# Slot-attention stage: the drain of the last four groups rewritten as straight-line code on four engines

A Trainium2 kernel in raw Bass, reviewed for correctness before it was run.

## The reference

~~~python
import numpy as np
import jax
import jax.numpy as jnp
def _softmax(x, axis=-1):
    return jax.nn.softmax(x, axis=axis)
def _gelu(x):
    return jax.nn.gelu(x, approximate=True)
def _silu(x):
    return jax.nn.silu(x)
def _sigmoid(x):
    return jax.nn.sigmoid(x)
def _layernorm(x, axis=-1, eps=1e-05):
    m = jnp.mean(x, axis=axis, keepdims=True)
    v = jnp.var(x, axis=axis, keepdims=True)
    return (x - m) / jnp.sqrt(v + eps)
def _scatter_add(tgt, idx, src, axis=0):
    return tgt.at[idx].add(src)
def _segment_sum(src, seg, n):
    return jax.ops.segment_sum(src, seg, n)
kernel_name = 'mk_decoder_postln_d1_seqx_r8_77d78c'
def setup_inputs(seed: int=0):
    np.random.seed(seed)
    _w = jnp.asarray
    def _rec_inputs():
        import jax
        import jax.numpy as jnp
        _rk = jax.random.key(seed)
        x = -9.806e-05 + 1 * jax.random.normal(jax.random.fold_in(_rk, 1), (64, 128, 128), jnp.float32)
        _lenS = 128 - jax.random.randint(jax.random.fold_in(_rk, 7), (64,), 0, max(1, 128 // 4) + 1, jnp.int32)
        _lenS2 = 77 - jax.random.randint(jax.random.fold_in(_rk, 8), (64,), 0, max(1, 77 // 4) + 1, jnp.int32)
        _ctx_1024P = jax.random.normal(jax.random.fold_in(_rk, 11), (64, 16, 128), jnp.float32)
        _ctx_1024c = jax.random.dirichlet(jax.random.fold_in(_rk, 511), 0.3 * jnp.ones((16,), jnp.float32), (64, 77))
        _ctx_1024t = jnp.einsum('bsk,bkd->bsd', _ctx_1024c, _ctx_1024P)
        _ctx_1024t = _ctx_1024t * jax.lax.rsqrt(jnp.mean(jnp.square(_ctx_1024t)) + 1e-12) * 0.953939
        ctx_1024 = -1.52775e-05 + 0.999936 * (_ctx_1024t + 0.3 * jax.random.normal(jax.random.fold_in(_rk, 611), (64, 77, 128), jnp.float32))
        return (x, ctx_1024)
    x, ctx_1024 = _rec_inputs()
    def _L0_attn_setup():
        import jax, jax.numpy as jnp
        import numpy as np
        D_CONV = 4
        DT_RANK = 64
        D_STATE = 16
        def silu(v):
            return v * jax.nn.sigmoid(v)
        key = jax.random.key(seed)
        ks = jax.random.split(key, 10)
        B, L, d_model, d_inner = (2, 256, 128, 256)
        def nrm(k, shape, scale):
            return jax.random.normal(k, shape, dtype=jnp.float32) * scale
        A = jnp.tile(jnp.arange(1, D_STATE + 1, dtype=jnp.float32), (d_inner, 1))
        return {'x': nrm(ks[0], (B, L, d_model), 1.0), 'W_in': nrm(ks[1], (d_model, 2 * d_inner), d_model ** (-0.5)), 'conv_w': nrm(ks[2], (d_inner, D_CONV), D_CONV ** (-0.5)), 'conv_b': nrm(ks[3], (d_inner,), 0.02), 'W_x': nrm(ks[4], (d_inner, DT_RANK + 2 * D_STATE), d_inner ** (-0.5)), 'W_dt': nrm(ks[5], (DT_RANK, d_inner), DT_RANK ** (-0.5)), 'b_dt': nrm(ks[6], (d_inner,), 0.02), 'A_log': jnp.log(A), 'D': jnp.ones((d_inner,), dtype=jnp.float32), 'W_out': nrm(ks[7], (d_inner, d_model), d_inner ** (-0.5))}
    _L0_attn_all = _L0_attn_setup()
    _L0_attn_in = {k: v for k, v in _L0_attn_all.items() if k in ('W_in', 'conv_w', 'conv_b', 'W_x', 'W_dt', 'b_dt', 'A_log', 'D', 'W_out')}
    del _L0_attn_all
    def _L0_xattn_setup():
        import jax, jax.numpy as jnp
        import numpy as np
        D = 128
        NUM_ITERS = 3
        EPS = 1e-06
        SCALE = D ** (-0.5)
        def rmsnorm(x, w, eps=EPS):
            return x * jax.lax.rsqrt(jnp.mean(x * x, axis=-1, keepdims=True) + eps) * w
        def gru_cell(x, h, wih, whh, bih, bhh):
            gx = x @ wih.T + bih
            gh = h @ whh.T + bhh
            xr, xz, xn = jnp.split(gx, 3, axis=-1)
            hr, hz, hn = jnp.split(gh, 3, axis=-1)
            r = jax.nn.sigmoid(xr + hr)
            z = jax.nn.sigmoid(xz + hz)
            n = jnp.tanh(xn + r * hn)
            return (1.0 - z) * n + z * h
        key = jax.random.key(seed)
        ks = jax.random.split(key, 8)
        B, K, M, d = (8, 64, 512, D)
        w_std = d ** (-0.5)
        return {'slots': jax.random.normal(ks[0], (B, K, d), jnp.float32), 'P': jax.random.normal(ks[1], (B, M, d), jnp.float32), 'Wq': jax.random.normal(ks[2], (d, d), jnp.float32) * w_std, 'Wk': jax.random.normal(ks[3], (d, d), jnp.float32) * w_std, 'Wv': jax.random.normal(ks[4], (d, d), jnp.float32) * w_std, 'gru_wih': jax.random.normal(ks[5], (3 * d, d), jnp.float32) * w_std, 'gru_whh': jax.random.normal(ks[6], (3 * d, d), jnp.float32) * w_std, 'gru_bih': jnp.zeros((3 * d,), jnp.float32), 'gru_bhh': jnp.zeros((3 * d,), jnp.float32), 'slot_norm_w': jnp.ones((d,), jnp.float32), 'input_norm_w': jnp.ones((d,), jnp.float32)}
    _L0_xattn_all = _L0_xattn_setup()
    _L0_xattn_in = {k: v for k, v in _L0_xattn_all.items() if k in ('Wq', 'Wk', 'Wv', 'gru_wih', 'gru_whh', 'gru_bih', 'gru_bhh', 'slot_norm_w', 'input_norm_w')}
    del _L0_xattn_all
    def _L0_ffn_setup():
        import jax, jax.numpy as jnp
        import numpy as np
        B, S, H, FFN, E = (2, 256, 128, 512, 8)
        key = jax.random.key(seed)
        k0, k1, k2, k3 = jax.random.split(key, 4)
        return {'hidden_states': jax.random.normal(k0, (B, S, H), dtype=jnp.float32), 'Wr': jax.random.normal(k1, (H, E), dtype=jnp.float32) * 0.02, 'br': jnp.zeros((E,), dtype=jnp.float32), 'W1': jax.random.normal(k2, (E, H, FFN), dtype=jnp.float32) * 0.02, 'W2': jax.random.normal(k3, (E, FFN, H), dtype=jnp.float32) * 0.02}
    _L0_ffn_all = _L0_ffn_setup()
    _L0_ffn_in = {k: v for k, v in _L0_ffn_all.items() if k in ('Wr', 'br', 'W1', 'W2')}
    del _L0_ffn_all
    return {'x': x, 'ctx_1024': ctx_1024, 'L0_attn_W_in': _L0_attn_in['W_in'], 'L0_attn_conv_w': _L0_attn_in['conv_w'], 'L0_attn_conv_b': _L0_attn_in['conv_b'], 'L0_attn_W_x': _L0_attn_in['W_x'], 'L0_attn_W_dt': _L0_attn_in['W_dt'], 'L0_attn_b_dt': _L0_attn_in['b_dt'], 'L0_attn_A_log': _L0_attn_in['A_log'], 'L0_attn_D': _L0_attn_in['D'], 'L0_attn_W_out': _L0_attn_in['W_out'], 'L0_xattn_Wq': _L0_xattn_in['Wq'], 'L0_xattn_Wk': _L0_xattn_in['Wk'], 'L0_xattn_Wv': _L0_xattn_in['Wv'], 'L0_xattn_gru_wih': _L0_xattn_in['gru_wih'], 'L0_xattn_gru_whh': _L0_xattn_in['gru_whh'], 'L0_xattn_gru_bih': _L0_xattn_in['gru_bih'], 'L0_xattn_gru_bhh': _L0_xattn_in['gru_bhh'], 'L0_xattn_slot_norm_w': _L0_xattn_in['slot_norm_w'], 'L0_xattn_input_norm_w': _L0_xattn_in['input_norm_w'], 'L0_ffn_Wr': _L0_ffn_in['Wr'], 'L0_ffn_br': _L0_ffn_in['br'], 'L0_ffn_W1': _L0_ffn_in['W1'], 'L0_ffn_W2': _L0_ffn_in['W2']}
def reference(x, ctx_1024, L0_attn_W_in, L0_attn_conv_w, L0_attn_conv_b, L0_attn_W_x, L0_attn_W_dt, L0_attn_b_dt, L0_attn_A_log, L0_attn_D, L0_attn_W_out, L0_xattn_Wq, L0_xattn_Wk, L0_xattn_Wv, L0_xattn_gru_wih, L0_xattn_gru_whh, L0_xattn_gru_bih, L0_xattn_gru_bhh, L0_xattn_slot_norm_w, L0_xattn_input_norm_w, L0_ffn_Wr, L0_ffn_br, L0_ffn_W1, L0_ffn_W2):
    import jax
    import jax.numpy as jnp
    def _L0_attn_ref(x, W_in, conv_w, conv_b, W_x, W_dt, b_dt, A_log, D, W_out):
        import jax, jax.numpy as jnp
        import numpy as np
        D_CONV = 4
        DT_RANK = 64
        D_STATE = 16
        def silu(v):
            return v * jax.nn.sigmoid(v)
        B, L, _ = x.shape
        d_inner = W_dt.shape[1]
        xz = x @ W_in
        xb, z = jnp.split(xz, 2, axis=-1)
        xp = jnp.pad(xb, ((0, 0), (D_CONV - 1, 0), (0, 0)))
        xc = sum((xp[:, k:k + L, :] * conv_w[:, k] for k in range(D_CONV))) + conv_b
        xb = silu(xc)
        x_dbl = xb @ W_x
        dt_low, Bm, Cm = jnp.split(x_dbl, [DT_RANK, DT_RANK + D_STATE], axis=-1)
        dt = jax.nn.softplus(dt_low @ W_dt + b_dt)
        A = -jnp.exp(A_log)
        def step(h, inp):
            dt_t, B_t, C_t, x_t = inp
            dA = jnp.exp(A * dt_t[..., None])
            h = h * dA + (x_t * dt_t)[..., None] * B_t[:, None, :]
            y = jnp.einsum('bdn,bn->bd', h, C_t)
            return (h, y)
        xs = (dt.swapaxes(0, 1), Bm.swapaxes(0, 1), Cm.swapaxes(0, 1), xb.swapaxes(0, 1))
        h0 = jnp.zeros((B, d_inner, D_STATE), dtype=x.dtype)
        _, ys = jax.lax.scan(step, h0, xs)
        y = ys.swapaxes(0, 1) + xb * D
        out = y * silu(z)
        return out @ W_out
    def _L0_xattn_ref(slots, P, Wq, Wk, Wv, gru_wih, gru_whh, gru_bih, gru_bhh, slot_norm_w, input_norm_w):
        import jax, jax.numpy as jnp
        import numpy as np
        D = 128
        NUM_ITERS = 3
        EPS = 1e-06
        SCALE = D ** (-0.5)
        def rmsnorm(x, w, eps=EPS):
            return x * jax.lax.rsqrt(jnp.mean(x * x, axis=-1, keepdims=True) + eps) * w
        def gru_cell(x, h, wih, whh, bih, bhh):
            gx = x @ wih.T + bih
            gh = h @ whh.T + bhh
            xr, xz, xn = jnp.split(gx, 3, axis=-1)
            hr, hz, hn = jnp.split(gh, 3, axis=-1)
            r = jax.nn.sigmoid(xr + hr)
            z = jax.nn.sigmoid(xz + hz)
            n = jnp.tanh(xn + r * hn)
            return (1.0 - z) * n + z * h
        Pn = rmsnorm(P, input_norm_w)
        k_proj = Pn @ Wk.T
        v_proj = Pn @ Wv.T
        for _ in range(NUM_ITERS):
            sn = rmsnorm(slots, slot_norm_w)
            q_proj = sn @ Wq.T
            scores = jnp.einsum('bkd,bmd->bkm', q_proj, k_proj) * SCALE
            attn = jax.nn.softmax(scores, axis=-2)
            attn = attn / (jnp.sum(attn, axis=-1, keepdims=True) + EPS)
            updates = jnp.einsum('bkm,bmd->bkd', attn, v_proj)
            slots = gru_cell(updates, slots, gru_wih, gru_whh, gru_bih, gru_bhh)
        return slots
    def _L0_ffn_ref(hidden_states, Wr, br, W1, W2):
        import jax, jax.numpy as jnp
        import numpy as np
        B, S, H, FFN, E = (2, 256, 128, 512, 8)
        b, s, h = hidden_states.shape
        x = hidden_states.reshape(-1, h)
        route = jax.nn.sigmoid(x @ Wr + br)
        max_prob = jnp.max(route, axis=1, keepdims=True)
        max_ind = jnp.argmax(route, axis=1)
        out = jnp.zeros_like(x)
        n_experts = Wr.shape[1]
        for e in range(n_experts):
            mask = (max_ind == e)[:, None].astype(x.dtype)
            y = jax.nn.gelu(x @ W1[e], approximate=False) @ W2[e]
            out = out + mask * y
        out = out * max_prob
        return out.reshape(b, s, h)
    x = _layernorm(x + _L0_attn_ref(x, L0_attn_W_in, L0_attn_conv_w, L0_attn_conv_b, L0_attn_W_x, L0_attn_W_dt, L0_attn_b_dt, L0_attn_A_log, L0_attn_D, L0_attn_W_out), axis=-1)
    x = _layernorm(x + _L0_xattn_ref(x, ctx_1024, L0_xattn_Wq, L0_xattn_Wk, L0_xattn_Wv, L0_xattn_gru_wih, L0_xattn_gru_whh, L0_xattn_gru_bih, L0_xattn_gru_bhh, L0_xattn_slot_norm_w, L0_xattn_input_norm_w), axis=-1)
    x = _layernorm(x + _L0_ffn_ref(x, L0_ffn_Wr, L0_ffn_br, L0_ffn_W1, L0_ffn_W2), axis=-1)
    return x
_drawn_inputs = setup_inputs
def setup_inputs(seed=0):
    import zlib
    import numpy as np
    out = dict(_drawn_inputs(seed))
    spreads = {'L0_attn_D': (1.0, 0.2),
     'L0_xattn_gru_bih': (0.0, 0.1),
     'L0_xattn_gru_bhh': (0.0, 0.1),
     'L0_xattn_slot_norm_w': (1.0, 0.6),
     'L0_xattn_input_norm_w': (1.0, 0.2),
     'L0_ffn_br': (0.0, 0.273)}
    factors = {'L0_attn_conv_b': 3.873, 'L0_attn_b_dt': 8.0}
    for name, (base, spread) in spreads.items():
        noise = np.random.default_rng([zlib.crc32(name.encode()), seed]).standard_normal(out[name].shape)
        drawn = base * np.exp(spread * noise) if base else spread * noise
        out[name] = jnp.asarray(drawn.astype(out[name].dtype))
    for name, factor in factors.items():
        out[name] = (out[name] * factor).astype(out[name].dtype)
    return out
~~~

## The kernel before

This version passed the check below.

Parts that the change does not touch are left out, as marked.

~~~python
from contextlib import ExitStack
import concourse.bass as bass
from concourse import mybir
ALU = mybir.AluOpType
ACT = mybir.ActivationFunctionType
F32 = mybir.dt.float32
BF16 = mybir.dt.bfloat16
I32 = mybir.dt.int32
AX_X = mybir.AxisListType.X
P = 128
GB = 4
T = GB * P
HUGE = 1.0e30
LN_EPS = 1e-5
RMS_EPS = 1e-6
ROWS = 256
XROW = P + 2
SPARE = 2048
NOWHERE = 1.0e6
def after(count_per_group, k, g):
    return g * count_per_group + (k + 1)
def need(eng, sem, value):
# ... lines 23 to 28 left out
def places(nc, stage):
    def sb(name, shape, dt=F32):
        return stage.enter_context(nc.sbuf_tensor(name, shape, dt))
    def psum(name, shape, dt=F32):
        return stage.enter_context(nc.psum_tensor(name, shape, dt))
    def sem(name):
        return stage.enter_context(nc.semaphore(name))
    return sb, psum, sem
def build_program(nc, t, out):
    x, ctx_in = t["x"], t["ctx_1024"]
    B, L, D = x.shape
    DI = t["L0_attn_D"].shape[0]
    NS = t["L0_attn_A_log"].shape[1]
    R = t["L0_attn_W_dt"].shape[0]
    C = DI // P
    NG = B // GB
    NT = B * L
    assert L == P and D == P and C == 2 and R + 2 * NS == 96 and T == 512 and NG % 2 == 0
    NE = t["L0_ffn_Wr"].shape[1]
    xs = nc.dram_tensor("sorted_x", [NE * NT + SPARE, XROW], F32).ap()
    with ExitStack() as stack:
        ident = stack.enter_context(nc.sbuf_tensor("ident", [P, P], F32))
        base = stack.enter_context(nc.sbuf_tensor("base", [P, NE], F32))
        base_start = stack.enter_context(nc.sbuf_tensor("base_start", [P, NE], F32))
        e_index = stack.enter_context(nc.sbuf_tensor("e_index", [P, NE], F32))
        scattered = [stack.enter_context(nc.semaphore(f"scattered{k}")) for k in range(2)]
        last_dest = [stack.enter_context(nc.semaphore(f"last_dest{k}")) for k in range(2)]
        last_rows = [stack.enter_context(nc.semaphore(f"last_rows{k}")) for k in range(2)]
        row = [stack.enter_context(nc.sbuf_tensor(f"row{k}", [P, GB, XROW], F32)) for k in range(4)]
        dest_f = [stack.enter_context(nc.sbuf_tensor(f"dest_f{k}", [P, GB], F32)) for k in range(4)]
        dest = [stack.enter_context(nc.sbuf_tensor(f"dest{k}", [P, GB], I32)) for k in range(4)]
        pieces = row, dest_f, dest, scattered, last_dest, last_rows
        NJ = (NT + NE * (ROWS - 1)) // ROWS
        m_half3 = stack.enter_context(nc.sbuf_tensor("m_half3", [P, 2, ROWS // P], F32))
        all_ones = stack.enter_context(nc.sbuf_tensor("all_ones", [P, NE], F32))
        j_index = stack.enter_context(nc.sbuf_tensor("j_index", [P, NJ], F32))
        const3 = stack.enter_context(nc.semaphore("const3"))
        tile_consts = m_half3, all_ones, j_index, const3
        with ExitStack() as first_two:
            M = ctx_in.shape[1]
            x1T = first_two.enter_context(nc.sbuf_tensor("x1T", [P, NT], F32))
            whhT = first_two.enter_context(nc.sbuf_tensor("whhT", [P, 3 * P], F32))
            kq_rows = nc.dram_tensor("kq_rows", [NG, P, GB * M], F32).ap()
            vw_rows = nc.dram_tensor("vw_rows", [NG, GB * M, 3 * P], F32).ap()
            kq_stored = first_two.enter_context(nc.semaphore("kq_stored"))
            vw_stored = first_two.enter_context(nc.semaphore("vw_stored"))
# ... lines 75 to 88 left out
def mamba_stage(nc, t, sb, psum, sem, x1T, ident, made, NG, NS, C, R):
    KW = t["L0_attn_conv_w"].shape[1]
    XW = R + 2 * NS
    U = NS * C
    POOL_FEEDS = [3, 7, 11, 15]
    DVE_FEEDS = [n for n in range(NS) if n not in POOL_FEEDS]
    RING = 4
    DA_RING = 3
    PAIRS = NS // 2
    SLOTS = 4
    M = t["ctx_1024"].shape[1]
    SCALE = float(P) ** -0.5
# ... lines 101 to 144 left out
    bc_dram = nc.dram_tensor("bc_rows", [2, 2, NS, T], F32).ap()
# ... lines 146 to 182 left out
    NW = 9
    MISC_PRE = ["xT", "xb0", "xb1", "dbl", "dt0", "dt1"]
    UNITS = ["P", "K", "V0", "V1", "V2"]
    UNIT_ROWS = [min(P, GB * M - k * P) for k in range(3)]
    PE_UNIT = {5: "P", 9: "K", 13: "V0", 14: "V1", 15: "V2"}
    ACT_UNIT = {6: "P", 10: "K", 14: "V0", 15: "V1"}
    BANK = {"P": 0, "K": 1, "V0": 0, "V1": 0, "V2": 0, "xT": 1, "z0": 1, "xb0": 0, "xb1": 1, "z1": 0, "dbl": 1, "dt0": 0, "dt1": 1, "out": 0, "var": 1}
    ACT_PRE = ["xT", "xb0", "xb1", "dbl", "relu0", "abs0", "relu1", "abs1", "exp", "ln"]
    ACT_TAIL = ["cent", "sq", "lnv", "rstd"]
    POOL_PRE = ["dt", "dtx", "first"]
    PE_SLOT = {0: ["xT"], 1: ["xb0"], 2: ["xb1"], 5: ["dbl"], 7: ["dt0", "dt1"]}
    ACT_SLOT = {1: ["xT"], 4: ["xb0", "xb1"], 6: ["dbl"], 8: ["relu0", "abs0", "relu1", "abs1"], 9: ["exp", "ln"]}
    POOL_SLOT = {10: ["dt"], 11: ["dtx", "first"]}
# ... lines 196 to 300 left out
    def _(pool):
# ... lines 302 to 329 left out
        def group(g, par, first, last):
            for n in range(NS):
# ... lines 332 to 335 left out
                pool.wait_ge(c_loaded[slot], row_value(g, n))
                if first and n == 1:
                    pool.wait_ge(w_scaled, KW)
                if first and n == 2:
                    pool.wait_ge(s_made, 4)
                pool.tensor_tensor(hc[:, n % RING], state[:, n % RING], over_c(c_rows[:, slot, n % 2]), ALU.mult).then_inc(hc_ready, 1)
# ... lines 342 to 344 left out
                if n + RING in POOL_FEEDS:
                    feed(g, par, n + RING)
                elif n + RING - NS in POOL_FEEDS and not last:
                    feed(g + 1, 1 - par, n + RING - NS)
        over_groups(pool, group)
    @blk.scalar
    def _(act):
# ... lines 352 to 359 left out
        def prepare(g, par, name):
            c = int(name[-1]) if name[-1] in "01" else 0
            if name == "xT":
                act.wait_ge(misc_full, misc("xT", g))
# ... lines 364 to 407 left out
        def read_unit(g, name):
# ... lines 409 to 412 left out
            elif name == "K":
                need(act, kq_stored, 16 * g)
                act.activation(kq_out[:], bank[:, 0:GB * M], ACT.Copy, scale=w_slot[:, 0:1]).then_inc(u_read, 1)
            else:
                k = int(name[1])
                need(act, vw_stored, 32 * g)
# ... lines 419 to 448 left out
        def group(g, par, first, last):
            for n in range(NS):
# ... lines 451 to 454 left out
                if n + 2 in DVE_FEEDS:
                    copy_b(g, n + 2)
                elif n + 2 >= NS and not last:
                    copy_b(g + 1, n + 2 - NS)
                if n < NS - 1:
# ... lines 460 to 462 left out
                if not last:
                    for name in ACT_SLOT.get(n, []):
                        prepare(g + 1, 1 - par, name)
                if n == 0 and not first:
                    read_unit(g - 1, "V2")
                if not first and n == 11:
                    centred(g - 1)
                if n == 12:
                    gates(g)
                if not first and n == 14:
                    log_variance(g - 1)
                    root(g - 1)
# ... lines 475 to 482 left out
    def _(dve):
# ... lines 484 to 511 left out
        def scan(g, par, n, c):
            u = n * C + c
            dve.wait_ge(da_ready, after(U, u, g))
            if c == 0 and n in POOL_FEEDS:
                dve.wait_ge(pool_fed, fed_count(POOL_FEEDS, g, n))
            if c == 0 and n in DVE_FEEDS:
                dve.wait_ge(dve_fed, fed_count(DVE_FEEDS, g, n))
            if c == 0:
# ... lines 520 to 522 left out
        def group(g, par, first, last):
            for n in range(NS):
                if n + 1 in DVE_FEEDS:
                    feed(g, par, n + 1)
                elif n == NS - 1 and not last:
                    feed(g + 1, 1 - par, 0)
                scan(g, par, n, 0)
                scan(g, par, n, 1)
                if not first and n == 2:
                    gated(g - 1)
                if not first and n == 15:
                    normed(g - 1)
        over_groups(dve, group)
# ... lines 536 to 538 left out
    def _(pe):
# ... lines 540 to 570 left out
        def fill_z(g, c, last):
            if c == 1:
                if not last:
                    pe.wait_ge(act_pre, apre("abs0", g + 1))
                need(pe, act_tail, atail("sq", g - 1))
            else:
                pe.wait_ge(u_read, unit("K", g))
            pe.matmul(ps_misc[BANK[f"z{c}"]][:], w_in[:, (C + c) * P:(C + c + 1) * P], x_slot(g), start=True, stop=True).then_inc(z_full, 1)
        def project(g, last):
# ... lines 580 to 582 left out
            elif g == NG - 1:
                pe.wait_ge(u_read, unit("V2", g))
            else:
                pe.wait_ge(u_read, unit("P", g + 1))
            bank = ps_misc[BANK["out"]]
# ... lines 588 to 590 left out
        def variance(g):
            pe.wait_ge(act_tail, atail("sq", g))
            if g == NG - 1:
                pe.wait_ge(x1_ready, g)
            else:
                pe.wait_ge(z_gated, after(C, 0, g + 1))
            pe.matmul(ps_misc[BANK["var"]][:], all_one[:], sq[:], start=True, stop=True).then_inc(tail_full, 1)
        def fill_unit(g, name, last):
            bank = ps_misc[BANK[name]]
            if name == "P":
                pe.wait_ge(ctx_loaded, 16 * g + 16)
                if last:
                    pe.wait_ge(u_read, unit("V2", g - 1))
                else:
                    pe.wait_ge(act_pre, apre("xb0", g + 1))
                for b in range(GB):
                    ins = pe.transpose(bank[:, b * M:(b + 1) * M], ctx[:, b], ident[0:M, 0:M])
            elif name == "K":
                pe.wait_ge(u_read, unit("P", g))
                if last:
                    pe.wait_ge(x1_ready, g - 1)
                else:
                    pe.wait_ge(act_pre, apre("abs1", g + 1))
                ins = pe.matmul(bank[:, 0:GB * M], kq_w[:], ctxT[:], start=True, stop=True)
            else:
                k = int(name[1])
                if k == 0:
                    pe.wait_ge(z_gated, after(C, 1, g))
                else:
                    pe.wait_ge(u_read, unit(f"V{k - 1}", g))
                ins = pe.matmul(bank[0:UNIT_ROWS[k], 0:3 * P], ctxT[:, k * P:k * P + UNIT_ROWS[k]], vw_w[:], start=True, stop=True)
# ... lines 622 to 648 left out
        def group(g, par, first, last):
            for n in range(NS):
                if not last:
                    for name in PE_SLOT.get(n, []):
                        fill_misc(g + 1, 1 - par, name)
                if not first and n == 9:
                    project(g - 1, last)
                if n == 11:
                    fill_z(g, 0, last)
                    fill_z(g, 1, last)
                if not first and n == 13:
                    variance(g - 1)
                if n in PE_UNIT:
                    fill_unit(g, PE_UNIT[n], last)
                if n == 0 and not first:
                    add_y(g - 1, 1 - par, NS - 1)
                if n > 0:
# ... lines 666 to 671 left out
ITERS = 3
def slot_stage(nc, t, sb, psum, sem, blk, slot_over, x1T, ident, made, xs, pieces, tile_consts, base, base_start, e_index, NG):
    M = t["ctx_1024"].shape[1]
    NQ = NG // 2
    SCALE = float(P) ** -0.5
    RING = 8
# ... lines 678 to 680 left out
    NE = t["L0_ffn_Wr"].shape[1]
    CAP = (xs.shape[0] - SPARE) // NE
    PER = CAP // (NQ * P)
    assert PER * NQ * P == CAP and SPARE == 2 * PER * P
    xs_pages = xs[0:NE * CAP].rearrange("(e q p r) d -> q p e (r d)", e=NE, q=NQ, p=P)
    xs_spare = xs[NE * CAP:].rearrange("(h p r) d -> p h (r d)", h=2, p=P)
    FOUR = 4
    units = [(q * FOUR + k, j) for q in range(NG // FOUR) for j in range(ITERS) for k in range(FOUR)]
    place_of = {unit: n for n, unit in enumerate(units)}
    N = len(units)
    ROUND = FOUR * ITERS
    ready = {}
    for g in range(NG):
        spread = 2 * (g % FOUR) if g < NG - FOUR - 1 else 5 if g < NG - FOUR else 0
        ready[place_of[g, ITERS - 1] + 3 + spread] = g
    LAST = N + 6
    END = NG - FOUR
    def kept_row(g):
        return g % 2 if g < NG - 2 else 2 + g % 2
    ctx = sb("ctx", [M, 2, GB, P])
    ctx_sq = sb("ctx_sq", [M, 2, GB, P])
    ctx_ss = sb("ctx_ss", [M, 2, GB])
    ctx_r = sb("ctx_r", [M, RING, GB])
    kq = sb("kq", [P, RING, GB * M])
    vw = sb("vw", [M, RING, GB, 3 * P])
    bih = sb("bih", [P, 3])
    bhh = sb("bhh", [P, 3])
    bias = sb("bias", [P, 3])
    ones = sb("ones", [P, P])
    mean_one = sb("mean_one", [P, 1])
    m_half = sb("m_half", [P, GB])
# ... lines 712 to 761 left out
    COUNT_AT = 2 * (P + NE)
    def count_bank(g):
        return ps_u[:, COUNT_AT:] if g < END else ps_r
    MOMENTS = ["stats", "mv"]
    CHOICE = ["top", "less", "cand", "which", "hot", "upto"]
    RANKS = ["based", "base", "chosen", "dest_f"]
    END_LOGITS = ["veps", "scaled", "logits"]
    LOGITS = ["veps", "rstd", "scaled", "logits"]
    LABELS = ["gate", "id", "next_id"]
    MAXIMA = ["s", "mx", "nmx"]
    INVERSE = ["rse", "rser"]
    STATE = ["keep", "mix", "h"]
# ... lines 774 to 831 left out
    def post(n, late):
        g = ready.get(n - late)
        return g if g is not None and g < END else None
    def end(n, late):
        g = ready.get(n - late)
        return g if g is not None and g >= END else None
    def h_in(n):
        g, j = units[n]
        return x1T[:, g * T:(g + 1) * T] if j == 0 else h[g % RING][:]
    def wait_h(eng, n):
        g, j = units[n]
# ... lines 843 to 846 left out
    def root_at(g):
        return g if g < FOUR else (g // FOUR - 1) * ROUND + ITERS * (g % FOUR) + 4
    def ctx_parts(n):
        for g in range(1, NG):
            if n == root_at(g) - (1 if g < FOUR else 2):
                yield g, range(0, 2)
            if n == root_at(g) - 1:
# ... lines 854 to 916 left out
    def _(pool):
# ... lines 918 to 961 left out
        def logits(g):
# ... lines 963 to 970 left out
            pool.tensor_tensor(lg[k][:], lg[k][:], b_r[:].rearrange("p (o e) -> p o e", o=1).broadcast_to([P, GB, NE]), ALU.add).then_inc(logits_made, 1)
        def end_root(g):
            k = g % FOUR
            pool.wait_ge(end_logits, ev(END_LOGITS, "veps", g - END))
            pool.tensor_tensor(rstd2[k][:], rstd2[k][:], m_half[:], ALU.pow).then_inc(end_rooted, 1)
        def normed(g):
            k, m = g % 2, g % FOUR
            hold(pool, scattered[k], 16 * GB * (g // 2), passed2[1])
            for b in range(GB):
                ins = pool.tensor_scalar(row[k][:, b, 0:P], tok[m][:, b, 0:P], mv2[m][:, b, 0:1], rstd2[m][:, b:b + 1], ALU.subtract, ALU.mult)
            ins.then_inc(rows_done, 1)
        def labels(g):
            k = g % 2
            hold(pool, choice_made, ev(CHOICE, "top", g), passed2[1])
            pool.tensor_scalar(row[k][:, :, P], top[g % FOUR][:], 0.5, 0.5, ALU.mult, ALU.add).then_inc(labels_made, 1)
            pool.tensor_copy(row[k][:, :, P + 1], ids[:, k]).then_inc(labels_made, 1)
            hold(pool, labels_made, ev(LABELS, "id", g), passed2[1])
            pool.tensor_scalar_add(ids[:, k], ids[:, k], float(2 * T)).then_inc(labels_made, 1)
        def last_labels(g):
            k, r = g % 2, kept_row(g)
            hold(pool, choice_made, ev(CHOICE, "top", g), passed2[1])
            pool.tensor_scalar(row[r][:, :, P], top[g % FOUR][:], 0.5, 0.5, ALU.mult, ALU.add).then_inc(last_rows[k], 1)
            pool.tensor_copy(row[r][:, :, P + 1], ids[:, k]).then_inc(last_rows[k], 1)
        def scatter(g):
            k, r = g % 2, kept_row(g)
            hold(pool, ranks_made, ev(RANKS, "dest_f", g), passed2[1])
            pool.tensor_copy(dest[r][:], dest_f[r][:]).then_inc(dest_cast, 1)
            hold(pool, padded, (g // 2) * 16 + 16, passed2[1])
            hold(pool, dest_cast, g + 1, passed2[1])
            if g >= END:
                hold(pool, end_rows, g - END + 1, passed2[1])
            if g == NG - 2:
                hold(pool, last_rows[k], 2, passed2[1])
            for b in range(GB):
                pool.indirect_dma_start(xs, bass.IndirectOffsetOnAxis(ap=dest[r][:, b:b + 1], axis=0), row[r][:, b, :], None).then_inc(scattered[k], 16)
        for n in range(LAST):
            if live(n):
                root(n)
            if n == 0:
                root_ctx(0)
            if live(n - 2):
                halve(n - 2)
            g = post(n, 0)
            if g is not None:
                residual(g)
            g = post(n, 6)
            if g is not None:
                scatter(g)
            g = end(n, 3)
            if g is not None:
                labels(g) if g < NG - 2 else last_labels(g)
                if g < NG - 1:
                    scatter(g)
            g = post(n, 4)
            if g is not None:
                normed(g)
            g = post(n, 2)
            if g is not None:
                logits(g)
            g = post(n, 5)
            if g is not None:
                labels(g)
            g = end(n, 1)
            if g is not None:
                end_root(g)
            for g in ctx_roots(n):
                root_ctx(g)
        pool.wait_ge(padded, NQ * 16)
    @blk.scalar
    def _(act):
        def sum_ctx(g, batches):
            k, turn = g % 2, g // 2
            act.wait_ge(ctx_loaded[k], 16 * turn + 16)
            need(act, ctx_root[k], 2 * turn)
            for b in batches:
                act.activation(ctx_sq[:, k, b], ctx[:, k, b], ACT.Square, scale=SCALE, accum_out=ctx_ss[:, k, b:b + 1]).then_inc(ctx_sumsq[k], 1)
        def square(n):
            wait_h(act, n)
            need(act, ssq_full, n - 1)
            act.activation(sq[n % 2][:], h_in(n), ACT.Square).then_inc(squared, 1)
        def copy_scores(n):
            act.wait_ge(scores_full, n + 1)
            act.copy(sc[n % 2][:], ps_s[0:M]).then_inc(scored, 1)
# ... lines 1054 to 1067 left out
        def gate_z(n):
            act.wait_ge(z_full, n + 1)
            need(act, state_made, ev(STATE, "mix", n - 1))
            act.activation(tz[:], ps_z[:], ACT.Tanh, bias=bias[:, 1:2], scale=0.5).then_inc(z_read, 1)
        def gate_new(n):
            act.wait_ge(pre_done, n + 1)
            act.activation(nn[:], pre[:], ACT.Tanh, bias=bih[:, 2:3]).then_inc(new_read, 1)
        def read_u(g, part):
            act.wait_ge(u_full, g + 1)
            need(act, rows_done, g - FOUR + 1)
            bank = ps_u if part == 0 else ps_rs
            act.copy(tok[g % FOUR][:, 2 * part:2 * part + 2].rearrange("p b d -> p (b d)"), bank[:, 0:2 * (P + NE)]).then_inc(u_read, 1)
        def route_tanh(g):
            if g < END:
                act.wait_ge(logits_made, ev(LOGITS, "logits", g))
            else:
                act.wait_ge(end_logits, ev(END_LOGITS, "logits", g - END))
            act.activation(route[g % FOUR][:], lg[g % FOUR][:], ACT.Tanh, scale=0.5).then_inc(routed, 1)
        square(0)
        sum_ctx(0, range(GB))
        act.wait_ge(prep_v, 5)
        act.wait_ge(const2, 18)
        for n in range(LAST):
            if live(n - 3):
                gate_new(n - 3)
            if live(n):
                copy_scores(n)
            g = end(n, 1)
            if g is not None:
                read_u(g, 0)
                read_u(g, 1)
            if live(n - 2):
                gate_hn(n - 2)
                gate_r(n - 2)
            g = end(n, 2)
            if g is not None:
                route_tanh(g)
            if live(n + 1):
                square(n + 1)
            if live(n):
                exps(n)
            g = post(n, 1)
            if g is not None:
                read_u(g, 0)
                read_u(g, 1)
            if live(n - 2):
                gate_z(n - 2)
            g = post(n, 3)
            if g is not None:
                route_tanh(g)
            for g, batches in ctx_parts(n):
                sum_ctx(g, batches)
    @blk.vector
    def _(dve):
        def mean_sq(n):
            dve.wait_ge(ssq_full, n + 1)
            dve.tensor_scalar_add(ms[n % 2][:], ps_r[:, 0:GB], RMS_EPS).then_inc(meaned, 1)
        def maxima(n):
            g, j = units[n]
            p = n % 2
            dve.wait_ge(scored, n + 1)
            dve.wait_ge(spread_full, n + 1)
            dve.tensor_tensor(sc[p][:], sc[p][:], ps_rs[0:M], ALU.mult).then_inc(maxima_made, 1)
            hold(dve, maxima_made, ev(MAXIMA, "s", n), passed2[0])
            dve.reduce_max(mx[p][:], sc[p][:].rearrange("m (b s) -> m b s", b=GB), AX_X).then_inc(maxima_made, 1)
            dve.wait_ge(maxima_made, ev(MAXIMA, "mx", n))
            if j == 0:
                hold(dve, ctx_root[g % 2], 2 * (g // 2) + 2, passed2[0])
# ... lines 1136 to 1146 left out
        def weights(n):
# ... lines 1148 to 1153 left out
            ins.then_inc(weighed, 1)
        def reset(n):
            dve.wait_ge(hn_read, n + 1)
            dve.wait_ge(r_read, n + 1)
            dve.scalar_tensor_tensor(rh[:], tr[:], 1.0, hnb[:], ALU.add, ALU.mult).then_inc(reset_done, 1)
        def new_in(n):
            dve.wait_ge(reset_done, n + 1)
            dve.wait_ge(xn_full, n + 1)
            dve.tensor_tensor(pre[:], rh[:], ps_xn[:], ALU.add).then_inc(pre_done, 1)
        def kept(n):
            dve.wait_ge(z_read, n + 1)
            dve.wait_ge(halved, n + 1)
            dve.scalar_tensor_tensor(keep[:], tz[:], 1.0, half[n % 2][:], ALU.add, ALU.mult).then_inc(state_made, 1)
        def mixed(n):
            dve.wait_ge(new_read, n + 1)
            dve.scalar_tensor_tensor(mix[:], tz[:], 1.0, nn[:], ALU.subtract, ALU.mult).then_inc(state_made, 1)
        def new_h(n):
            g, j = units[n]
            dve.wait_ge(state_made, ev(STATE, "mix", n))
            if j == 0:
                need(dve, summed, g - RING + 1)
            dve.scalar_tensor_tensor(h[g % RING][:], mix[:], -0.5, keep[:], ALU.mult, ALU.add).then_inc(state_made, 1)
        def end_residual(g):
            dve.wait_ge(u_full, g - 1)
            dve.wait_ge(state_made, ev(STATE, "h", place_of[g, ITERS - 1]))
            dve.tensor_tensor(res2[g % 2][:], h[g % RING][:], x1T[:, g * T:(g + 1) * T], ALU.add).then_inc(end_summed, 1)
        def statistics(g):
            k = g % FOUR
            dve.wait_ge(u_read, 2 * g + 2)
# ... lines 1183 to 1191 left out
        def over_b(ap):
            return ap.rearrange("p (o e) -> p o e", o=1).broadcast_to([P, GB, NE])
        def end_veps(g):
            k = g % FOUR
            hold(dve, moments_made, ev(MOMENTS, "mv", g), passed2[0])
            dve.tensor_scalar_add(rstd2[k][:], mv2[k][:, :, 1], LN_EPS).then_inc(end_logits, 1)
        def end_scaled(g):
            k = g % FOUR
            dve.wait_ge(end_rooted, g - END + 1)
            dve.tensor_tensor(lg[k][:], tok[k][:, :, P:], over_e(rstd2[k][:]), ALU.mult).then_inc(end_logits, 1)
            hold(dve, end_logits, ev(END_LOGITS, "scaled", g - END), passed2[0])
            dve.tensor_tensor(lg[k][:], lg[k][:], over_b(b_r[:]), ALU.add).then_inc(end_logits, 1)
        def end_norm(g):
            k, m, r = g % 2, g % FOUR, kept_row(g)
            if g < NG - 2:
                dve.wait_ge(scattered[k], 16 * GB * (g // 2))
# ... lines 1208 to 1210 left out
            if g >= NG - 2:
                dve.wait_ge(end_rows, g - END + 1)
                dve.sem_inc(last_rows[k], 1)
        def highest(g):
            k = g % FOUR
            dve.wait_ge(routed, g + 1)
# ... lines 1217 to 1222 left out
            dve.tensor_reduce(which[k][:], cand[k][:], AX_X, ALU.min).then_inc(choice_made, 1)
        def chosen_expert(g):
            k = g % FOUR
            hold(dve, choice_made, ev(CHOICE, "which", g), passed2[0])
# ... lines 1227 to 1229 left out
            dve.tensor_tensor_scan(upto[k][:].rearrange(flat), carry[:].rearrange(flat), hot[k][:].rearrange(flat), 0.0, ALU.mult, ALU.add).then_inc(choice_made, 1)
        def ranks(g):
            k, n = g % FOUR, NE * GB
            counts = count_bank(g)
# ... lines 1234 to 1237 left out
            dve.tensor_tensor(base[:], base[:], counts[:, n:n + NE], ALU.add).then_inc(ranks_made, 1)
        def destinations(g):
            hold(dve, ranks_made, ev(RANKS, "base", g), passed2[0])
            dve.tensor_tensor(place[g % FOUR][:], place[g % FOUR][:], hot[g % FOUR][:], ALU.mult).then_inc(ranks_made, 1)
            hold(dve, ranks_made, ev(RANKS, "chosen", g), passed2[0])
            if g < NG - 2:
                need(dve, dest_cast, g - 1)
            dve.tensor_reduce(dest_f[kept_row(g)][:], place[g % FOUR][:].rearrange("p e b -> p b e"), AX_X, ALU.add).then_inc(ranks_made, 1)
            if g == NG - 1:
                dve.wait_ge(ranks_made, ev(RANKS, "dest_f", g))
                dve.sem_inc(last_dest[g % 2], 1)
                dve.sem_inc(slot_over, 1)
        dve.wait_ge(w_in_place, 16 * 4)
        dve.tensor_tensor(bias[:, 0:2], bih[:, 0:2], bhh[:, 0:2], ALU.add).then_inc(prep_v, 1)
        dve.wait_ge(prep_v, 1)
        dve.tensor_scalar_mul(bias[:, 0:2], bias[:, 0:2], 0.5).then_inc(prep_v, 1)
        dve.tensor_scalar_mul(bias[:, 2:3], bhh[:, 2:3], 0.5).then_inc(prep_v, 1)
        dve.tensor_copy(w_rows[:, 0:P], ident[:]).then_inc(prep_v, 1)
        dve.wait_ge(prep_pe, 1)
        dve.scalar_tensor_tensor(w_rows[:, P:], ps_u[:, 0:NE], -1.0 / P, w_r[:], ALU.mult, ALU.add).then_inc(prep_v, 1)
        dve.wait_ge(const2, 18)
        for n in range(LAST):
            if live(n):
                mean_sq(n)
            g = post(n, 2)
            if g is not None:
                statistics(g)
            if live(n - 3):
                kept(n - 3)
                mixed(n - 3)
                new_h(n - 3)
            g = end(n, 0)
            if g is not None:
                end_residual(g)
            if live(n - 1):
                denominators(n - 1)
            if live(n):
                maxima(n)
            if live(n - 2):
                reset(n - 2)
            if live(n - 1):
                weights(n - 1)
            g = post(n, 5)
            if g is not None:
                ranks(g)
                destinations(g)
            g = post(n, 4)
            if g is not None:
                highest(g)
                chosen_expert(g)
            g = end(n, 1)
            if g is not None:
                statistics(g)
                end_veps(g)
            if live(n - 2):
                new_in(n - 2)
            if live(n):
                normaliser(n)
            g = end(n, 2)
            if g is not None:
                highest(g)
                chosen_expert(g)
            g = end(n, 1)
            if g is not None:
                end_scaled(g)
                end_norm(g)
            g = end(n, 2)
            if g is not None:
                ranks(g)
                destinations(g)
    @blk.tensor
    def _(pe):
        made_u = [0]
        made_counts = [0]
        def make_u(g, n):
            k = g % 2
            need(pe, u_read, 2 * made_u[0])
            need(pe, ranks_made, ev(RANKS, "base", min(made_counts[0], END) - 1))
            pe.wait_ge(maxima_made, ev(MAXIMA, "s", min(n, N - 1)))
            if g < END:
                pe.wait_ge(summed, g + 1)
            else:
                pe.wait_ge(end_summed, g - END + 1)
            for b in range(GB):
                at_col = (b % 2) * (P + NE)
                bank = ps_u if b < 2 else ps_rs
                ins = pe.matmul(bank[:, at_col:at_col + P + NE], res2[k][:, b * P:(b + 1) * P], w_rows[:], start=True, stop=True)
            ins.then_inc(u_full, 1)
            made_u[0] += 1
        def count(g):
            k, n = g % FOUR, NE * GB
            counts = count_bank(g)
            if g < END:
                need(pe, u_read, 2 * made_u[0])
            else:
                need(pe, r_read, N)
                need(pe, ranks_made, ev(RANKS, "base", g - 1))
# ... lines 1335 to 1379 left out
        def gate_x(n, k, bank, full, adds):
            g, j = units[n]
            if j == 0 and k == 0:
                pe.wait_ge(vw_loaded[g % RING], 16 * (g // RING) + 16)
            pe.wait_ge(weighed, n + 1)
            for b in range(GB):
                ins = pe.matmul(bank[:, b * P:(b + 1) * P], vw[:, g % RING, b, k * P:(k + 1) * P], at[n % 2][:, b * P:(b + 1) * P],
                                start=not adds, stop=not adds or b == GB - 1, skip_group_check=True)
            ins.then_inc(full, 1)
        pe.wait_ge(const2, 2)
        ssq(0)
        scores(0)
        pe.wait_ge(const2, 18)
        pe.wait_ge(w_in_place, 16 * 4)
        pe.matmul(ps_u[:, 0:NE], ones[:], w_r[:], start=True, stop=True).then_inc(prep_pe, 1)
        for n in range(LAST):
            if live(n - 2):
                gate_hn(n - 2)
                pe.wait_ge(meaned, min(n + 1, N))
                gate_h(n - 2, 0, ps_r, r_read)
                gate_x(n - 2, 0, ps_r, r_full, True)
            g = post(n, 5)
            if g is not None:
                count(g)
            if live(n - 1):
                den(n - 1)
            if live(n):
                root_spread(n)
            if live(n - 2):
                gate_h(n - 2, 1, ps_z, z_read)
            if live(n - 1):
                den_spread(n - 1)
            g = post(n, 1)
            if g is not None:
                if g == 0:
                    pe.wait_ge(prep_v, 5)
                make_u(g, n)
            if live(n - 2):
                gate_x(n - 2, 1, ps_z, z_full, True)
                need(pe, pre_done, n - 2)
                gate_x(n - 2, 2, ps_xn, xn_full, False)
            g = end(n, 0)
            if g is not None:
                make_u(g, n)
            g = end(n, 2)
            if g is not None:
                count(g)
            if live(n + 1):
                ssq(n + 1)
                scores(n + 1)
def expert_stage(nc, t, sb, psum, sem, blk, slot_over, ident, xs, pieces, tile_consts, base, base_start, e_index, out):
    NE = t["L0_ffn_Wr"].shape[1]
    FF = t["L0_ffn_W1"].shape[2]
    FC = FF // P
    B = out.shape[0]
    NQ = B // (2 * GB)
    NT = B * P
    NJ = (NT + NE * (ROWS - 1)) // ROWS
    HALVES = ROWS // P
    NBUF = 6
    PEEL = 9
    row, dest_f, dest, scattered, last_dest, last_rows = pieces
    m_half3, all_ones, j_index, const3 = tile_consts
    row, dest_f, dest = row[2:], dest_f[2:], dest[2:]
    assert NBUF % 2 == 0 and (NJ - PEEL) % NBUF == 0 and PEEL % 2 == 1 and PEEL >= NBUF and FC == 4
    w1 = sb("w1", [P, NBUF, FF])
    w2 = sb("w2", [P, NBUF, FC, P])
# ... lines 1447 to 1488 left out
    N_STEPS = 15
    AHEAD = 3
# ... lines 1491 to 1500 left out
    def earlier(buf, turn, back):
        return (buf - back) % NBUF, turn if buf >= back else turn - 1
    def within(j, back):
        return not isinstance(j, int) or back <= j < NJ + back
    def width(j):
        return min(2, NJ - j) if isinstance(j, int) else 2
    @blk.sync
    def _(sp):
# ... lines 1509 to 1528 left out
    def _(pool):
# ... lines 1530 to 1545 left out
        def tile(j, buf, turn, half):
            if buf % 2 == 0 and within(j, 4):
                root(j - 4, earlier(buf, turn, 4)[0], half - 2)
            if within(j, 6):
# ... lines 1550 to 1576 left out
    def _(dve):
# ... lines 1578 to 1633 left out
        def tile(j, buf, turn, half):
            if within(j, 0):
                column(j, buf)
            if buf % 2 and within(j, 5):
                shift(j - 5, earlier(buf, turn, 5)[0], half - 2)
            if within(j, 3):
                last, last_turn = earlier(buf, turn, 3)
                gated(j - 3, last, last_turn)
                moments(j - 3, last)
            if buf % 2 == 0 and within(j, 4):
                variances(j - 4, earlier(buf, turn, 4)[0], half - 2)
        over_tiles(dve, tile, 5)
# ... lines 1646 to 1681 left out
_INS = ['x', 'ctx_1024', 'L0_attn_W_in', 'L0_attn_conv_w', 'L0_attn_conv_b', 'L0_attn_W_x', 'L0_attn_W_dt',
# ... lines 1683 to 1685 left out
def kernel(**inputs):
# ... lines 1687 to 1692 left out
    for name in _INS:
        a = np.ascontiguousarray(inputs[name])
        arrays[f"in_{name}"] = a
        tensors[name] = nc.dram_tensor(f"in_{name}", a.shape, mb.dt.from_np(a.dtype), kind="ExternalInput").ap()
    out = nc.dram_tensor("out_x", OUT_SHAPE, F32, kind="ExternalOutput").ap()
# ... lines 1698 to 1700 left out
OUT_SHAPE = (64, 128, 128)
~~~

## The change

The shared software-pipelined loop of the slot stage ran to `N + 6`, and the last four groups passed through it in lockstep. The change stops each engine's loop about when its recurrent work ends and writes out the remaining work in a hand-chosen order. Vector work of neighbouring groups is interleaved so that less time goes to waiting for ScalarE, TensorE and GpSimd. `scatter` is split into `destined` and the DMA issues, so that the late `end_root` calls can run between halves of a scatter.

~~~diff
--- before.py
+++ after.py
@@ -692,9 +692,8 @@
     ready = {}
     for g in range(NG):
         spread = 2 * (g % FOUR) if g < NG - FOUR - 1 else 5 if g < NG - FOUR else 0
         ready[place_of[g, ITERS - 1] + 3 + spread] = g
-    LAST = N + 6
     END = NG - FOUR
     def kept_row(g):
         return g % 2 if g < NG - 2 else 2 + g % 2
     ctx = sb("ctx", [M, 2, GB, P])
@@ -990,9 +989,9 @@
             k, r = g % 2, kept_row(g)
             hold(pool, choice_made, ev(CHOICE, "top", g), passed2[1])
             pool.tensor_scalar(row[r][:, :, P], top[g % FOUR][:], 0.5, 0.5, ALU.mult, ALU.add).then_inc(last_rows[k], 1)
             pool.tensor_copy(row[r][:, :, P + 1], ids[:, k]).then_inc(last_rows[k], 1)
-        def scatter(g):
+        def destined(g):
             k, r = g % 2, kept_row(g)
             hold(pool, ranks_made, ev(RANKS, "dest_f", g), passed2[1])
             pool.tensor_copy(dest[r][:], dest_f[r][:]).then_inc(dest_cast, 1)
             hold(pool, padded, (g // 2) * 16 + 16, passed2[1])
@@ -1000,11 +999,13 @@
             if g >= END:
                 hold(pool, end_rows, g - END + 1, passed2[1])
             if g == NG - 2:
                 hold(pool, last_rows[k], 2, passed2[1])
-            for b in range(GB):
+        def scatter(g, batches):
+            k, r = g % 2, kept_row(g)
+            for b in batches:
                 pool.indirect_dma_start(xs, bass.IndirectOffsetOnAxis(ap=dest[r][:, b:b + 1], axis=0), row[r][:, b, :], None).then_inc(scattered[k], 16)
-        for n in range(LAST):
+        for n in range(N + 2):
             if live(n):
                 root(n)
             if n == 0:
                 root_ctx(0)
@@ -1014,14 +1015,10 @@
             if g is not None:
                 residual(g)
             g = post(n, 6)
             if g is not None:
-                scatter(g)
-            g = end(n, 3)
-            if g is not None:
-                labels(g) if g < NG - 2 else last_labels(g)
-                if g < NG - 1:
-                    scatter(g)
+                destined(g)
+                scatter(g, range(GB))
             g = post(n, 4)
             if g is not None:
                 normed(g)
             g = post(n, 2)
@@ -1034,8 +1031,22 @@
             if g is not None:
                 end_root(g)
             for g in ctx_roots(n):
                 root_ctx(g)
+        labels(END)
+        destined(END)
+        scatter(END, range(2))
+        end_root(END + 2)
+        scatter(END, range(2, GB))
+        labels(END + 1)
+        destined(END + 1)
+        scatter(END + 1, range(2))
+        end_root(END + 3)
+        scatter(END + 1, range(2, GB))
+        last_labels(END + 2)
+        destined(END + 2)
+        scatter(END + 2, range(GB))
+        last_labels(END + 3)
         pool.wait_ge(padded, NQ * 16)
     @blk.scalar
     def _(act):
         def sum_ctx(g, batches):
@@ -1086,9 +1097,9 @@
         square(0)
         sum_ctx(0, range(GB))
         act.wait_ge(prep_v, 5)
         act.wait_ge(const2, 18)
-        for n in range(LAST):
+        for n in range(N + 2):
             if live(n - 3):
                 gate_new(n - 3)
             if live(n):
                 copy_scores(n)
@@ -1116,8 +1127,16 @@
             if g is not None:
                 route_tanh(g)
             for g, batches in ctx_parts(n):
                 sum_ctx(g, batches)
+        gate_new(N - 1)
+        read_u(END + 2, 0)
+        read_u(END + 2, 1)
+        route_tanh(END + 1)
+        read_u(END + 3, 0)
+        read_u(END + 3, 1)
+        route_tanh(END + 2)
+        route_tanh(END + 3)
     @blk.vector
     def _(dve):
         def mean_sq(n):
             dve.wait_ge(ssq_full, n + 1)
@@ -1255,9 +1274,9 @@
         dve.tensor_copy(w_rows[:, 0:P], ident[:]).then_inc(prep_v, 1)
         dve.wait_ge(prep_pe, 1)
         dve.scalar_tensor_tensor(w_rows[:, P:], ps_u[:, 0:NE], -1.0 / P, w_r[:], ALU.mult, ALU.add).then_inc(prep_v, 1)
         dve.wait_ge(const2, 18)
-        for n in range(LAST):
+        for n in range(N + 1):
             if live(n):
                 mean_sq(n)
             g = post(n, 2)
             if g is not None:
@@ -1292,20 +1311,50 @@
             if live(n - 2):
                 new_in(n - 2)
             if live(n):
                 normaliser(n)
-            g = end(n, 2)
-            if g is not None:
-                highest(g)
-                chosen_expert(g)
             g = end(n, 1)
             if g is not None:
                 end_scaled(g)
                 end_norm(g)
-            g = end(n, 2)
-            if g is not None:
-                ranks(g)
-                destinations(g)
+        highest(END)
+        chosen_expert(END)
+        kept(N - 2)
+        mixed(N - 2)
+        new_h(N - 2)
+        end_residual(END + 2)
+        reset(N - 1)
+        statistics(END + 1)
+        end_veps(END + 1)
+        new_in(N - 1)
+        ranks(END)
+        destinations(END)
+        kept(N - 1)
+        end_scaled(END + 1)
+        mixed(N - 1)
+        new_h(N - 1)
+        end_residual(END + 3)
+        highest(END + 1)
+        chosen_expert(END + 1)
+        statistics(END + 2)
+        end_veps(END + 2)
+        end_norm(END + 1)
+        ranks(END + 1)
+        destinations(END + 1)
+        end_scaled(END + 2)
+        statistics(END + 3)
+        end_veps(END + 3)
+        highest(END + 2)
+        chosen_expert(END + 2)
+        end_norm(END + 2)
+        end_scaled(END + 3)
+        ranks(END + 2)
+        destinations(END + 2)
+        highest(END + 3)
+        chosen_expert(END + 3)
+        end_norm(END + 3)
+        ranks(END + 3)
+        destinations(END + 3)
     @blk.tensor
     def _(pe):
         made_u = [0]
         made_counts = [0]
@@ -1391,9 +1440,9 @@
         scores(0)
         pe.wait_ge(const2, 18)
         pe.wait_ge(w_in_place, 16 * 4)
         pe.matmul(ps_u[:, 0:NE], ones[:], w_r[:], start=True, stop=True).then_inc(prep_pe, 1)
-        for n in range(LAST):
+        for n in range(N + 2):
             if live(n - 2):
                 gate_hn(n - 2)
                 pe.wait_ge(meaned, min(n + 1, N))
                 gate_h(n - 2, 0, ps_r, r_read)
@@ -1418,16 +1467,19 @@
                 gate_x(n - 2, 1, ps_z, z_full, True)
                 need(pe, pre_done, n - 2)
                 gate_x(n - 2, 2, ps_xn, xn_full, False)
             g = end(n, 0)
-            if g is not None:
+            if g is not None and g < END + 2:
                 make_u(g, n)
-            g = end(n, 2)
-            if g is not None:
-                count(g)
             if live(n + 1):
                 ssq(n + 1)
                 scores(n + 1)
+        count(END)
+        make_u(END + 2, N - 1)
+        make_u(END + 3, N - 1)
+        count(END + 1)
+        count(END + 2)
+        count(END + 3)
 def expert_stage(nc, t, sb, psum, sem, blk, slot_over, ident, xs, pieces, tile_consts, base, base_start, e_index, out):
     NE = t["L0_ffn_Wr"].shape[1]
     FF = t["L0_ffn_W1"].shape[2]
     FC = FF // P
~~~

## The check

The check is the build for the chip, then a run in the instruction-level simulator with its race detector on. The run must end, and the outputs must be finite and agree with the reference within bounds. The ways it can end:

A. it passes
B. a data race: two accesses to the same memory (SBUF, PSUM or DRAM) that nothing orders, a PSUM bank conflict among them
C. a semaphore race: a wait that different increments can meet, or an increment or clear that is not ordered with a wait and can change what the wait sees
D. deadlock or hang: instructions wait on each other for ever, whether the build finds the cycle, the simulator stops, or the run times out
E. NaN or inf turns up in an output or on the way
F. wrong values: finite, but they differ from the reference by more than the check allows
G. a read of memory that was never written or still holds another tile's data, or an access out of bounds
H. the build refuses the kernel: no space, an operand or instruction that the hardware rules do not allow, or a check of the builder such as low-precision accumulation
I. the chip stops the program with an error

## The review, before the run

**Numbers.** NG = 16, N = 48 and END = 12. `ready` gives 43→11, 47→12, 48→13, 49→14 and 50→15.

**Loop bounds: safe.**
- Group 11 scatters at n = 49, inside Pool's `range(N + 2)`.
- Its `ranks` and `count` fall at n = 48, inside DVE's `range(N + 1)` and PE's `range(N + 2)`.
- No live unit is lost. `reset(47)`, `new_in(47)`, and `kept`, `mixed` and `new_h` for 46 and 47 are written out by hand.
- ScalarE's order is identical to the old one.

**Event counts: safe.**
- `end_logits` still counts veps, scaled, logits per group: `end_scaled(13)` precedes `end_veps(14)`, and `end_scaled(14)` precedes `end_veps(15)`.
- `state_made`, `moments_made`, `choice_made`, `ranks_made`, `end_summed` and `end_rows` stay in group order.

**Deadlock: none found.**
- `highest(12)` needs `route_tanh(12)`, which sits before `gate_z(47)` on ScalarE.
- `make_u(14)` needs `u_read` 28 and `end_summed` 3. `make_u(15)` needs `u_read` 30 and `end_residual(15)`. Both are reached.
- `end_scaled(14)` needs `end_root(14)`, which on Pool waits for `destinations(12)` and `end_veps(14)`. Both come earlier on DVE.
- `end_scaled(15)` needs `end_root(15)`, behind `destinations(13)`, also earlier.

**PSUM: safe.**
- Late counts use `ps_r` after `need(pe, r_read, N)` and the previous group's `base`.
- `ps_u` and `ps_rs` are refilled only after `u_read`.

**`res2`: safe.** `dve.wait_ge(u_full, g - 1)` covers reuse.

**`dest[1]`: safe.** `destined(13)` waits for `dest_f` 13, and DVE produces that after `end_norm(13)`.

**`row[1]`: least trusted.**
- `scatter(11)` is issued at n = 49. Its DMAs read `row[r][:, b, :]` with r = 1, all 130 columns, label columns included.
- The next writers of `row[1]` are `end_norm(13)` on DVE (columns 0:P) and `labels(13)` on Pool (`row[k][:, :, P]` and `row[k][:, :, P + 1]`).
- `labels` has no wait on `scattered`; its only guard is `hold(pool, choice_made, ev(CHOICE, "top", g), passed2[1])`.
- The only wait in the slot stage for `scatter(11)` to finish is in `end_norm(13)`: `dve.wait_ge(scattered[k], 16 * GB * (g // 2))`, that is `scattered[1]` ≥ 384.
- Before the change, `end_norm(13)` ran one trip before `highest(13)`. The `top` increment therefore carried that wait to Pool.
- Now DVE runs `highest(13)`, `chosen_expert(13)`, `statistics(14)`, `end_veps(14)` and only then `end_norm(13)`. `top` 13 no longer says anything about `scattered[1]`.

Pool's other waits before `labels(13)` do not help:
- `top` 12, `dest_f` 12, `padded`, `dest_cast` 13 and `end_rows` 1 are unrelated to `scattered[1]` at 384.
- `end_root(14)` waits for veps 14, which DVE also produces before `end_norm(13)`.
- Pool's last own hold on `scattered[1]` was in `normed(11)`, at 320.

Issuing `scatter(12)` later on the same queue is not completion either. The Trainium skill's "DMA: Bandwidth & Descriptors" makes the full completion semaphore the ordering an author has. Pool's label writes and the source reads of `scatter(11)` are therefore unordered. The gap in time may be long enough for correct values, but a happens-before detector should report it.

Group 12 is safe, because `end_norm(12)` remains in the loop at n = 48, before `highest(12)`. Groups 14 and 15 use fresh rows 2 and 3.

**`last_rows[0]`: second suspicion.** DVE's `sem_inc` in `end_norm(14)` now follows `top` 14, so it is unordered with the two increments of `last_labels(14)`. Pool waits for 2 of the 3. That wait comes after `dest_f` 14 and `dest_cast` 15, by which point all three increments have happened, so it is probably harmless.

**Build.** `LAST` is removed. A use left in a line not shown would stop the build, but all four visible loops were converted.

**Numerics.** Arithmetic is unchanged.

A 21%, B 61%, C 8%, D 4%, E 1%, F 2%, G 1%, H 2%, I 0%

Forecast: B

## The result

The version failed with a data race.

~~~text
RaceCondition: Single-core race (core 0)
WRITE(row1) without proper synchronization with prior op READ(row1) that updates scattered1 to 336, but this WRITE only waited on scattered1 >= 320. The prior op is SDMA packets on SWDGE queue 0 (qPoolDynamic) engines 0,1,2,3,4,5,6,7,8,9,10,11,12,13,14,15 (#44 on engine 0).
Prior Instruction I-9883 :  PL DMACopy out=[dt.float32@sorted_x_set:[[130, 67584], [1, 130]]] in=[dt.float32@row1_set:[[520, 128], [1, 130]], dt.int32@dest1_set:[[4, 128], [1, 1]], R[Pool_last_index_9881]] queue=qPoolDynamic mode=Copy oob_is_err=True cce_op=AluOpType.bypass single_packet=False ant_dge_precooked=False  update:S[scattered1]+=16
Current Instruction I-9927 :  PL TensorScalarPtr out=[dt.float32@row1_set+128:[[520, 128], [130, 4]]] in=[dt.float32@top1_set:[[4, 128], [1, 4]], 0.5, 0.5] op0=AluOpType.mult reverse0=False op1=AluOpType.add reverse1=False apply_transpose=False is_tensor_scalar_addr=False is_scalar_tensor_tensor=False is_tensor_tensor_scan=False negate_second_output=False  update:S[labels_made]++1
~~~

## The repair

A later version passed the same check. Against the failing version:

~~~diff
--- before.py
+++ after.py
@@ -975,18 +975,20 @@
         def normed(g):
             k, m = g % 2, g % FOUR
             hold(pool, scattered[k], 16 * GB * (g // 2), passed2[1])
             for b in range(GB):
                 ins = pool.tensor_scalar(row[k][:, b, 0:P], tok[m][:, b, 0:P], mv2[m][:, b, 0:1], rstd2[m][:, b:b + 1], ALU.subtract, ALU.mult)
             ins.then_inc(rows_done, 1)
         def labels(g):
             k = g % 2
             hold(pool, choice_made, ev(CHOICE, "top", g), passed2[1])
+            if g >= END:
+                hold(pool, scattered[k], 16 * GB * (g // 2), passed2[1])
             pool.tensor_scalar(row[k][:, :, P], top[g % FOUR][:], 0.5, 0.5, ALU.mult, ALU.add).then_inc(labels_made, 1)
             pool.tensor_copy(row[k][:, :, P + 1], ids[:, k]).then_inc(labels_made, 1)
             hold(pool, labels_made, ev(LABELS, "id", g), passed2[1])
             pool.tensor_scalar_add(ids[:, k], ids[:, k], float(2 * T)).then_inc(labels_made, 1)
         def last_labels(g):
             k, r = g % 2, kept_row(g)
             hold(pool, choice_made, ev(CHOICE, "top", g), passed2[1])
             pool.tensor_scalar(row[r][:, :, P], top[g % FOUR][:], 0.5, 0.5, ALU.mult, ALU.add).then_inc(last_rows[k], 1)
             pool.tensor_copy(row[r][:, :, P + 1], ids[:, k]).then_inc(last_rows[k], 1)
~~~

## Why

**The two accesses.** The message's WRITE goes to `row1_set+128` with `[130, 4]` and reads `top1_set`. That is the first line of `labels`, `pool.tensor_scalar(row[k][:, :, P], top[g % FOUR][:], 0.5, 0.5, ...)`, with k = 1 and g % 4 = 1. The message's READ is an indirect DMA out of `row1_set` that brings `scattered1` to 336.

**Which groups.** `scattered[1]` rises by 16 × GB = 64 per odd group. Groups 1, 3, 5, 7 and 9 bring it to 320, so 336 is the first of the four DMAs of `scatter(11)`. With `top1` and a Pool that has already waited for 320, the write is `labels(13)`. The 320 is Pool's own hold in `normed(11)`: `16 * GB * (g // 2)` with g = 11.

**What used to order them.** `labels` has no wait on `scattered`. For g < END that does no harm: `normed(g)` runs one trip earlier on the same engine and holds for the count itself.

For the last groups the rows are written on DVE by `end_norm`, so the wait `dve.wait_ge(scattered[k], 16 * GB * (g // 2))` lives there. Pool received it through increments that DVE made after that wait; in `labels` itself that is `hold(pool, choice_made, ev(CHOICE, "top", g), passed2[1])`. That hold carries it only if DVE runs `end_norm(g)` before `highest(g)`.

In the old loop it did. `ready` places group 13 at 48, so `end_norm(13)` came at n = 49 and `highest(13)` at n = 50. `destinations(12)`, at the end of n = 49, and `end_veps(14)`, at n = 50, also came after `end_norm(13)`, so `dest_f` 12 and veps 14, which Pool met before `labels(13)`, carried the wait as well.

**What the change did.** The straight-line DVE tail runs `highest(13)`, `chosen_expert(13)`, `statistics(14)`, `end_veps(14)` and then `end_norm(13)`. The `top` increment of group 13 now precedes the wait for 384, so meeting it proves nothing about `scatter(11)`. The other waits that Pool passes before `labels(13)` (`dest_f` 12, `padded`, `dest_cast`, `end_rows` 1, veps 14) do not carry 384 either.

`scatter(11)` reads all 130 columns of each row of `row[1]`, label columns included, so the two overlap at column 128. The second label write, `row[k][:, :, P + 1]`, had the same gap. The message names only the first.

**The repair.** The added lines are `if g >= END:` and `hold(pool, scattered[k], 16 * GB * (g // 2), passed2[1])`. For g = 13 this is `scattered[1]` ≥ 384, the total of the 24 DMAs of the six odd groups up to 11. When it is met, every DMA that reads the old `row[1]` has completed, and both label columns may be written.

That is a cure. It puts the missing ordering on the engine that writes, at the full count. It cannot deadlock on `scatter(11)`, which stands earlier in Pool's own program, at n = 49.

For g = 12 the new hold is redundant. `end_norm(12)` is still inside the DVE loop at n = 48, ahead of `highest(12)`, and already carries the wait for `scattered[0]` ≥ 384. Groups 14 and 15 go through `last_labels` into rows 2 and 3, which hold no earlier scatter.

The new DVE order, the split of `scatter` into `destined` and DMAs, and the reordered increments of `last_rows[0]` all stayed. The repaired version passed with them, so they are not the fault by themselves. Moving `end_norm(13)` back before `highest(13)` should also restore the order, at the price of the new interleaving (not run).

**Not settled.** The run stopped at the race, so nothing shows whether the values would have come out wrong, or what the added hold costs in time.

## On a chip

It could do harm on a chip: label columns of group 13 might be written into `row[1]` while DMAs of `scatter(11)` are still to read them, and group 11's rows would then leave with another group's gate and id. This rests on the code and on the skill page "DMA: Bandwidth & Descriptors", by which the full completion count is the ordering that a kernel author has after a DMA. How much time in fact separates the two accesses is not shown.

## The review in hindsight

The review named the buffer, both groups, both engines and the count, and forecast B. The deciding step was to ask where Pool gets its knowledge that `scatter(11)` has finished, and to find it only in `end_norm(13)` on another engine: "Before the change, `end_norm(13)` ran one trip before `highest(13)`. The `top` increment therefore carried that wait to Pool." Comparing that with the new list of DVE calls showed the link cut.

It then went through Pool's remaining waits one by one and gave the last own hold as 320, the figure that the tool prints. It also separated group 12, whose `end_norm` stays in the loop, from group 13, which explains why the detector objects only to the latter.

The second suspicion, `last_rows[0]`, was judged probably harmless. The repaired version passed with those lines unchanged.

## What to carry to other kernels

When a change reorders calls on one engine, list for each semaphore increment that moved what earlier waits on that engine it used to vouch for. A consumer on another engine may rely on such an inherited wait without naming the semaphore. For every write into a buffer that a DMA reads, find what orders it after the DMA: here, the wait for the DMA's full count (on a shared semaphore, the total through the last DMA that reads the buffer) on the writer itself, or a chain of increments that still comes after that wait. Where two engines write different columns of one buffer, check each writer separately.
